# A change to a kernel

A Trainium2 kernel in raw Bass. Each change is traced through the code before it is run; then its result is given, and at the end why.

## The inputs

From the reference program:

~~~python
kernel_name = 'mk_lm_tower_d1_tok_ids2048_r4_0e961c'
~~~

The reference program's inputs, by name, type and shape:

~~~text
x: int32 [2, 1024]
L0_tok_emb_table: float32 [128, 512]
L0_tok_norm_weight: float32 [512]
L0_tok_proj_weight: float32 [512, 512]
L0_attn_wq: float32 [512, 512]
L0_attn_wk: float32 [512, 128]
L0_attn_wv: float32 [512, 128]
L0_attn_wo: float32 [512, 512]
L0_ffn_w_gate: float32 [2048, 512]
L0_ffn_w_up: float32 [2048, 512]
L0_ffn_w_down: float32 [512, 2048]
~~~

## The kernel

This version passes the check below. Parts that the changes do not touch are left out, as marked.

~~~python
import concourse.bass as bass
from concourse import mybir
from contextlib import ExitStack
ALU = mybir.AluOpType
ACT = mybir.ActivationFunctionType
AX = mybir.AxisListType
F32 = mybir.dt.float32
# ... lines 8 to 14 stand in the diff
HID = 2048
TOK = B * SEQ
DC = D // P
HC = HID // P
TILES = TOK // P
BLK = 256
TPB = BLK // P
BLOCKS = TOK // BLK
# ... lines 23 to 28 left out
CH = 1024
NCH = 24
SHIFT = 3 * CH
# ... lines 32 to 35 left out
POOL_HALVES = tuple(i for i in range(FIRST_HALVES, NCH) if i % 2 == 0)
EPS_RMS, EPS_LN = 1e-6, 1e-5
# ... lines 38 to 43 stand in the diff
YT_SLOT = (12, 20)
FIRST_SLOTS = dict(wo=(19, 21), ln=(21, 21), xhat=(21, 21), xn=(22, 23), fetch=(21, 22), m=(23, 3))
# ... lines 46 to 54 stand in the diff
    ctx = ExitStack()
    with ctx:
# ... lines 57 to 60 left out
        wbuf = sb("ffn_weights", 2 * NCH * CH + SHIFT, F16)
        gated = sb("gated_split", 2 * HC * BLK, F16)
        gth, gtl = (gated[:, i * HC * BLK:(i + 1) * HC * BLK].rearrange("p (j n) -> p j n", j=HC) for i in (0, 1))
        Wo = sb("wo_split", 2 * DC * D, F16)
        Woh, Wol = (Wo[:, i * DC * D:(i + 1) * DC * D].rearrange("p (c n) -> p c n", c=DC) for i in (0, 1))
        act = sb("xnT_and_h1", 2 * 4096 + 4 * 1024, F16)
        xTh, xTl = ([act[:, b * 2048 + i * 1024:b * 2048 + (i + 1) * 1024].rearrange("p (c n) -> p c n", c=DC)
# ... lines 68 to 80 left out
        ident = sb("ident", P, F32)
# ... lines 82 to 87 left out
        ag, g2, th = ([agth[:, (2 * i + j) * BLK:(2 * i + j + 1) * BLK] for j in (0, 1)] for i in (0, 1, 2))
# ... lines 89 to 91 left out
        sc = sb("scales", 64, F32)
        pm = sb("part_max", 64, F32)
        idx = sb("indices", 3 * TILES, I32)
        idx_x, idx_l, idx_g = (idx[:, i * TILES:(i + 1) * TILES] for i in range(3))
# ... lines 96 to 99 left out
        def half(i, h):
            return wbuf[:, i * 2 * CH + h * CH:i * 2 * CH + (h + 1) * CH]
        def gu_w(j, up, c, h):
            return half(j, h)[:, up * 512 + c * P:up * 512 + (c + 1) * P]
        def dn_w(j, h):
            return half(16 + j // 2, h)[:, (j % 2) * D:(j % 2 + 1) * D]
        outs = [wbuf[:, NCH * 2 * CH + i * 1024:NCH * 2 * CH + (i + 1) * 1024].bitcast(F32) for i in range(2)]
        g32 = gated[:, :].bitcast(F32)
        t_proj = g32[:, 0:2048].rearrange("p (k n) -> p k n", k=DC)
        t_projc = g32[:, 2048:4096].rearrange("p (k n) -> p k n", k=DC)
        L0 = g32[:, 0:4096]
        a32 = act[:, :].bitcast(F32)
        t_w = a32[:, 0:3072].rearrange("p (k n) -> p k n", k=DC)
# ... lines 113 to 118 stand in the diff
        t_row = WT[:, 0:3072]
        t_q = WT[:, 0:2048]
# ... lines 121 to 132 left out
        t_junk = raw_pair(9).bitcast(F16)
        t_sq = raw_pair(8).bitcast(F16)
        t_diag32 = agth[:, 0:P]
# ... lines 136 to 145 left out
        t_xl = q0f[:, 1250:1266]
        t_xg = q0f[:, 1266:1282]
        t_ri = q0f[:, 1282:1298].bitcast(I32)
        t_rhi = q0f[:, 1298:1314].bitcast(I32)
        t_rlo = q0f[:, 1314:1330].bitcast(I32)
# ... lines 151 to 153 left out
        ps = ctx.enter_context(nc.psum_tensor("banks", [P, 8 * 512], F32))
        bank = [ps[:, i * 512:(i + 1) * 512] for i in range(8)]
        bank16 = [b.bitcast(F16) for b in bank]
        f_bank = bank[0:3]
        b_Q, b_S, b_PV, b_tail = bank16[3], bank[4:6], bank[6], bank[7]
        def tail(t):
            return f_bank[0] if t == 0 else b_tail
        x_in, emb_in, embT_in, nw_in, w_in, wo_in = (sem(n) for n in ("x_in", "emb_in", "embT_in", "nw_in", "wqkv_in", "wo_in"))
        proj_in = [sem(f"proj{i}_in") for i in range(DC)]
        ffn_in = [sem(f"ffn_pair{i}_in") for i in range(12)]
# ... lines 164 to 172 stand in the diff
        rows_in, mL_in, mG_in = ([sem(f"{n}{k}_in") for k in range(TPB)] for n in ("token_rows", "local_max", "group_max"))
        m_rdy, mstep = sem("m_ready"), sem("m_step")
# ... lines 175 to 186 left out
        s_q, s_k, s_v, s_wo, s_g, s_u, s_d = (col(8 + i) for i in range(7))
        r_q, r_k, r_v = (col(16 + i) for i in range(3))
        c_exp, c_vo, c_tanh, c_gu, c_out, c_a = (col(20 + i) for i in range(6))
        POWQ, POWV, POWWO, POWG, POWD = 40, 42, 43, 44, 47
        def pw(i):
            return sc[:, i:i + 1]
        block = ctx.enter_context(nc.Block())
        @block.sync
        def _(sp):
            sp.dma_start(idx_x, x_col).then_inc(x_in, 16)
            sp.dma_start(e_embT.rearrange("p (k u) -> p k u", k=DC), embT).then_inc(embT_in, 16)
            sp.dma_start(t_nw, nw).then_inc(nw_in, 16)
            for k in range(DC):
                sp.dma_start(t_proj[:, k, :], projT[k * P:(k + 1) * P, :]).then_inc(proj_in[k], 16)
            sp.dma_start(e_emb, emb).then_inc(emb_in, 16)
            sp.dma_start(t_w, wqkv).then_inc(w_in, 16)
            def load_pair(i):
                sp.dma_start(raw_pair(i), ffn_w[i]).then_inc(ffn_in[i], 16)
# ... lines 205 to 214 stand in the diff
            for i in range(8):
                load_pair(i)
            write_table(0)
            for k in range(TPB):
                for landed in (rows_in[k], mL_in[k], mG_in[k]):
                    sp.wait_ge(landed, 16)
            sp.wait_ge(tab["gu_sq"], 16)
            load_pair(8)
            load_pair(9)
            sp.wait_ge(tab["seen_mm"], 1)
            load_pair(10)
            sp.wait_ge(tab["wo_lo"], 1)
            load_pair(11)
            write_table(1)
            for t in range(TILES):
                sp.wait_ge(fin_rdy, t + 1)
                sp.dma_start(out[t * P:(t + 1) * P, :], outs[t % 2]).then_inc(stored[t % 2], 16)
            for k in range(TPB):
                sp.wait_ge(stored[k], 16 * BLOCKS)
        @block.gpsimd
        def _(pool):
            g = nc.gpsimd
# ... lines 237 to 242 stand in the diff
            pool.wait_ge(consts, 3)
            g.affine_select(out=t_tri[:, 0:512], in_=t_tri[:, 0:512], compare_op=ALU.is_ge, fill=0.0, base=0,
# ... lines 245 to 247 left out
            g.affine_select(out=ident[:, :], in_=ident[:, :], compare_op=ALU.not_equal, fill=1.0, base=0,
                            pattern=[[-1, P]], channel_multiplier=1).then_inc(consts, 1)
            g.memset(t_q, 0.0).then_inc(tab["zeroed"], 1)
            g.memset(t_kst, 0.0)
            kst = t_kst.rearrange("p (g c) -> p g c", g=KV)
            g.memset(Va3[:, :, 2 * HD:PVW], 1.0).then_inc(tab["zeroed"], 1)
            pool.wait_ge(tab["zeroed"], 2)
            g.memset(kst[:, :, MROW:MROW + 2], ONE_K).then_inc(tab["zeroed"], 1)
            for kk in (KstA[:, :], KstB[:, :], *KbA):
                g.memset(kk, 0.0)
# ... lines 258 to 265 stand in the diff
                    pool.wait_ge(h1_rdy, t - TPB + 1)
# ... lines 267 to 292 stand in the diff
                pool.wait_ge(ffn_in[i // 2], 16)
                if i == 16:
                    pool.wait_ge(tab["dn_scaled"], 1)
# ... lines 296 to 298 left out
            def phase(n, att, ffn, m):
                at = FIRST_SLOTS if n == 0 else LATER_SLOTS
                for s in range(SLOTS):
                    if ffn and 1 <= s <= HC:
# ... lines 303 to 305 left out
                        g.tensor_tensor(gtl[:, j, :], g2[j % 2], gth[:, j, :], ALU.subtract).then_inc(gt_lo, 1)
                    if att and 1 <= s <= UPB:
                        V = n * UPB + s - 1
                        pool.wait_ge(wt_hi, V + 1)
                        g.tensor_tensor(WTl[V % RING], E[V % RING][:, :], WTh[V % RING], ALU.subtract).then_inc(wt_lo, 1)
                    if att and 5 <= s < UPB + 5 and s % 2 == 1:
# ... lines 312 to 319 left out
                        g.tensor_tensor(yv, pv[:, :, 0:HD], pv[:, :, HD:2 * HD], ALU.add).then_inc(num_rdy, 1)
# ... lines 321 to 325 left out
                    for k in range(TPB):
                        t = n * TPB + k
                        if att and s == at["fetch"][k] and t + TPB < TILES:
                            if t + TPB == TILES // B:
                                pool.wait_ge(g_out[1], 16)
                                for i in range(4):
                                    pool.wait_ge(l_out[1][i], 16)
                            fetch_rows(t + TPB)
                            fetch_max(t + TPB)
                    if n == 1:
# ... lines 336 to 344 stand in the diff
            phase(BLOCKS, False, True, BLOCKS - 1)
        @block.scalar
        def _(actq):
            a = nc.scalar
            for k in range(DC):
                actq.wait_ge(proj_in[k], 16)
                a.activation(t_junk[:, 512 * k:512 * (k + 1)], t_proj[:, k, :], ACT.Copy, scale=-1.0 / D,
                             accum_out=t_pmean[:, k:k + 1]).then_inc(tab["pmean"], 1)
            actq.wait_ge(emb_in, 16)
            a.activation(t_junk[:, 2048:2560], e_emb, ACT.Square, accum_out=st[:, 0:1]).then_inc(tab["ssq"], 1)
            for i in range(4):
                actq.wait_ge(tab["counts"], i + 1)
                a.activation(cT[:, i * 512:(i + 1) * 512], bank[i], ACT.Copy, scale=C_UP).then_inc(tab["counts_ev"], 1)
# ... lines 358 to 365 stand in the diff
                actq.wait_ge(ffn_in[i], 16)
                src = raw_pair(i).rearrange("p (c m n) -> p m c n", c=2, m=2)
                for m in range(2):
                    u = 2 * i + m
                    if u >= 2:
                        actq.wait_ge(tab["gu_sq"], u - 1)
# ... lines 372 to 379 stand in the diff
            actq.wait_ge(tab["zeroed"], 4)
            kv3 = bank[6][:, 0:256].rearrange("p (i g d) -> p i g d", i=2, d=HD)
# ... lines 382 to 408 stand in the diff
                if i == 0:
                    actq.wait_ge(tab["gu_scaled"], 1)
                    for b in range(B):
                        actq.wait_ge(g_out[b], 16)
                if i == 16:
                    actq.wait_ge(tab["dn_scaled"], 1)
                if i >= 2:
                    actq.wait_ge(split_lo, i - 1)
                last = a.activation(half(i, 0)[:, 0:512], raw(i)[:, 0:512], ACT.Copy, scale=s_g if i < 16 else s_d)
                if i not in POOL_HALVES:
                    last = a.activation(half(i, 0)[:, 512:1024], raw(i)[:, 512:1024], ACT.Copy, scale=s_u if i < 16 else s_d)
                last.then_inc(split_hi, 1)
            def phase(n, att, ffn, m):
                at = FIRST_SLOTS if n == 0 else LATER_SLOTS
                for s in range(SLOTS):
                    if ffn and 1 <= s <= HC:
                        j = s - 1
                        i = m * HC + j
                        actq.wait_ge(gu_rdy, i + 1)
                        if i > 1:
                            actq.wait_ge(a_rdy, i - 1)
                        a.activation(th[j % 2], f_bank[j % 3][:, 0:BLK], ACT.Tanh, scale=c_tanh).then_inc(th_rdy, 1)
                    if att and s < UPB:
                        V = n * UPB + s
                        actq.wait_ge(scores, V + 1)
                        if V >= RING:
                            actq.wait_ge(wt_lo, V - RING + 1)
                        a.activation(E[V % RING][:, :], b_S[V % 2], ACT.Exp, scale=c_exp).then_inc(exp_done, 1)
                    if ffn and 1 <= s <= HC:
                        j = s - 1
                        actq.wait_ge(g2_rdy, m * HC + j + 1)
                        a.activation(gth[:, j, :], g2[j % 2], ACT.Copy).then_inc(gt_hi, 1)
                    if att and 1 <= s <= UPB:
                        V = n * UPB + s - 1
                        actq.wait_ge(w_rdy, V + 1)
                        if V >= RING:
                            actq.wait_ge(pv_rdy, V - RING + 1)
                        a.activation(WTh[V % RING], E[V % RING][:, :], ACT.Copy).then_inc(wt_hi, 1)
                    if att and 4 <= s < UPB + 4 and s % 2 == 0:
                        i = (s - 4) // 2
                        k, gp = divmod(i, 4)
                        actq.wait_ge(pv_rdy, n * UPB + 2 * i + 2)
                        t = n * TPB + k
                        if gp == 0 and t >= TPB:
                            actq.wait_ge(y_rdy, t - TPB + 1)
                        w = 2 * REP * PVW
                        a.activation(PVs[k][:, gp * w:(gp + 1) * w], b_PV[:, 0:w], ACT.Copy).then_inc(pv_ev, 1)
                    for k in range(TPB):
                        t = n * TPB + k
                        if att and s == YT_SLOT[k]:
                            actq.wait_ge(yt_rdy, t + 1)
                            if t > 0:
                                actq.wait_ge(wo_rdy, t)
                            a.activation(yT[:, 0:D], tail(t), ACT.Copy).then_inc(yt_hi, 1)
                        if att and s == at["xn"][k]:
                            actq.wait_ge(xt_rdy, t + 1)
                            if t == 0:
                                actq.wait_ge(tab["groups"], 2)
                                for i in range(4):
                                    actq.wait_ge(l_out[1][i], 16)
                            if n >= 2:
                                actq.wait_ge(gu_rdy, (n - 1) * HC)
                            a.activation(xTh[n % 2][:, :, k * P:(k + 1) * P], tail(t).rearrange("p (c n) -> p c n", c=DC),
                                         ACT.Copy, scale=X_UP).then_inc(xt_hi, 1)
# ... lines 473 to 483 left out
        def _(dve):
            v = nc.vector
            steps = [0]
            def link(ins):
                steps[0] += 1
                ins.then_inc(vstep, 1)
                dve.wait_ge(vstep, steps[0])
            def rsqrt(half_x, y0, tmp):
                link(v.tensor_scalar(tmp.bitcast(I32), half_x.bitcast(I32), 1, None, ALU.logical_shift_right))
                link(v.tensor_scalar(y0.bitcast(I32), tmp.bitcast(I32), -1.0, RSQRT_MAGIC, ALU.mult, ALU.add))
                for _ in range(NEWTON):
                    link(v.scalar_tensor_tensor(tmp, y0, y0, half_x, ALU.mult, ALU.mult))
                    link(v.scalar_tensor_tensor(y0, tmp, 1.5, y0, ALU.subtract, ALU.mult))
            def rsqrt_pair(half_x, y0, tmp):
                for k in range(2):
                    last = v.tensor_scalar(tmp[k].bitcast(I32), half_x[k].bitcast(I32), 1, None, ALU.logical_shift_right)
                link(last)
                for k in range(2):
                    last = v.tensor_scalar(y0[k].bitcast(I32), tmp[k].bitcast(I32), -1.0, RSQRT_MAGIC, ALU.mult, ALU.add)
                link(last)
                for _ in range(NEWTON):
                    for k in range(2):
                        last = v.scalar_tensor_tensor(tmp[k], y0[k], y0[k], half_x[k], ALU.mult, ALU.mult)
                    link(last)
# ... lines 508 to 521 stand in the diff
                link(v.tensor_scalar(d.bitcast(I32), d.bitcast(I32), 0x7F800000, None, ALU.bitwise_and))
                link(v.reciprocal(sc[:, 60:60 + n], d))
            dve.wait_ge(x_in, 16)
            link(v.tensor_copy(t_xc, idx_x))
            dve.wait_ge(consts, 3)
            v.tensor_tensor(t_on.rearrange("p (t u) -> p t u", t=TILES),
                            t_iota_r.unsqueeze(1).broadcast_to([P, TILES, VOCAB]),
                            t_xc.unsqueeze(2).broadcast_to([P, TILES, VOCAB]), ALU.is_equal).then_inc(tab["onehot"], 1)
            dve.wait_ge(embT_in, 16)
            dve.wait_ge(nw_in, 16)
            v.tensor_tensor(t_eT, t_eT, t_nw.unsqueeze(2).broadcast_to([P, DC, VOCAB]), ALU.mult).then_inc(tab["eT"], 1)
            for k in range(DC):
                dve.wait_ge(tab["pmean"], k + 1)
                v.tensor_scalar(t_projc[:, k, :], t_proj[:, k, :], t_pmean[:, k:k + 1], None, ALU.add).then_inc(tab["projc"], 1)
            link(v.tensor_scalar(t_u256, t_u256, -1.0 / 256.0, None, ALU.mult))
            v.tensor_scalar(t_xg, t_xc, 8.0, None, ALU.mult)
            dve.wait_ge(consts, 6)
            v.tensor_scalar(t_uneg, id16[:, :], t_u256, None, ALU.mult)
# ... lines 540 to 548 stand in the diff
            for b in range(B):
                last = v.tensor_scalar(t_diag[:, b * P:(b + 1) * P], id16[:, :], t_rank[:, b:b + 1], None, ALU.mult)
            link(last)
            v.tensor_scalar(st[:, 25:26], t_u256, 1.0, None, ALU.mult).then_inc(tab["diag"], 1)
            dve.wait_ge(tab["p"], 1)
            link(v.bn_stats(st[:, 8:14], bank[4]))
            link(v.bn_aggr(st[:, 14:16], st[:, 8:14]))
            mean, var = st[:, 14:15], st[:, 15:16]
            v.tensor_scalar(st[:, 20:21], var, 0.5, None, ALU.mult)
            link(v.scalar_tensor_tensor(st[:, 16:17], mean, mean, var, ALU.mult, ALU.add))
# ... lines 559 to 574 stand in the diff
            link(last)
# ... lines 576 to 597 stand in the diff
                o = (1 - b) * 1024
                dve.wait_ge(tab["kb"], b + 1)
                v.tensor_copy(KbA[b][0:64, :], ps[0:64, o:o + 1024]).then_inc(tab["kb_ev"], 1)
                v.tensor_copy(KbB[b][64:128, :], ps[64:128, o:o + 1024]).then_inc(tab["kb_ev"], 1)
            key_table(0)
# ... lines 603 to 611 stand in the diff
                dve.wait_ge(tab["s_tab"], b + 1)
                v.tensor_copy(L[:, 0], S[:, 0]).then_inc(tab["scan"], 1)
# ... lines 614 to 621 stand in the diff
                link(v.memset(G[:, 0, :], NEG))
                dve.wait_ge(tab["scan"], 16 * b + 16)
                for j in range(1, 8):
                    last = v.tensor_tensor(G[:, j, :], G[:, j - 1, :], L[:, 15, j - 1, :], ALU.max)
# ... lines 626 to 654 stand in the diff
                if i in POOL_HALVES:
                    dve.wait_ge(split_hi_up, POOL_HALVES.index(i) + 1)
                if i > 0:
                    dve.wait_ge(split_lo, i)
                if i < 16:
                    v.scalar_tensor_tensor(half(i, 1)[:, 0:512], raw(i)[:, 0:512], s_g, half(i, 0)[:, 0:512],
                                           ALU.mult, ALU.subtract)
                    v.scalar_tensor_tensor(half(i, 1)[:, 512:1024], raw(i)[:, 512:1024], s_u, half(i, 0)[:, 512:1024],
                                           ALU.mult, ALU.subtract).then_inc(split_lo, 1)
                else:
                    v.scalar_tensor_tensor(half(i, 1), raw(i), s_d, half(i, 0), ALU.mult, ALU.subtract).then_inc(split_lo, 1)
            def place_max(t):
# ... lines 667 to 677 left out
                v.scalar_tensor_tensor(at[:, :, :, MROW + 1], mm, -1.0 / ONE_K, at[:, :, :, MROW], ALU.mult,
                                       ALU.subtract).then_inc(m_rdy, 1)
# ... lines 680 to 685 left out
            def store_rows(t):
# ... lines 687 to 690 left out
                v.scalar_tensor_tensor(outs[k], f_bank[1 + k], c_out, h1[t % 4], ALU.mult, ALU.add).then_inc(fin_rdy, 1)
            def phase(n, att, ffn, m):
                at = FIRST_SLOTS if n == 0 else LATER_SLOTS
                for s in range(SLOTS):
# ... lines 695 to 698 left out
                    if ffn and 1 <= s <= HC:
# ... lines 700 to 702 left out
                        v.scalar_tensor_tensor(ag[j % 2], th[j % 2], 1.0, f_bank[j % 3][:, 0:BLK], ALU.add,
                                               ALU.mult).then_inc(a_rdy, 1)
# ... lines 705 to 711 stand in the diff
                        t = n * TPB + s // UPT
# ... lines 713 to 716 left out
                    if att and 5 <= s < UPB + 5 and s % 2 == 1:
# ... lines 718 to 723 left out
                        v.reciprocal(rden[k][:, 8 * i:8 * i + 8], PVs[k][:, i * w:(i + 1) * w]
                                     .rearrange("p (h c) -> p h c", c=PVW)[:, :, 2 * HD]).then_inc(rd_rdy, 1)
                    for k in range(TPB):
                        t = n * TPB + k
                        if att and s == YT_SLOT[k]:
                            dve.wait_ge(yt_hi, t + 1)
                            v.tensor_tensor(yT[:, D:2 * D], tail(t), yT[:, 0:D], ALU.subtract).then_inc(yt_lo, 1)
                        if att and s == at["ln"][k]:
                            dve.wait_ge(wo_rdy, t + 1)
                            if t == 0:
                                for i in range(4):
                                    dve.wait_ge(l_out[1][i], 16)
                            if t >= 4:
                                dve.wait_ge(fin_rdy, t - 3)
                            v.scalar_tensor_tensor(h1[t % 4], tail(t), c_vo, h0g[k], ALU.mult, ALU.add).then_inc(h1_rdy, 1)
# ... lines 739 to 748 left out
                        if att and s == at["xn"][k]:
                            dve.wait_ge(xt_hi, t + 1)
                            v.scalar_tensor_tensor(xTl[n % 2][:, :, k * P:(k + 1) * P], tail(t).rearrange("p (c n) -> p c n", c=DC),
                                                   X_UP, xTh[n % 2][:, :, k * P:(k + 1) * P], ALU.mult, ALU.subtract).then_inc(xt_lo, 1)
# ... lines 753 to 763 left out
                    if n == 1:
                        for i in SPLIT_NEXT.get(s - 1, ()):
# ... lines 766 to 772 stand in the diff
                    if n == 0 and s == DN_SCALE_SLOT:
# ... lines 774 to 780 left out
            store_rows(TILES - 1)
        @block.tensor
        def _(pe):
            t = nc.tensor
            on = t_on.rearrange("p (t u) -> p t u", t=TILES)
# ... lines 786 to 788 left out
            for q in range(4):
                b, top = divmod(q, 2)
                for e in range(4 * (top + 1)):
                    src = on[:, b * per + e, :]
# ... lines 793 to 799 left out
            for k in range(DC):
                pe.wait_ge(proj_in[k], 16)
                last = t.matmul(bank[4], t_eT[:, k, :], t_proj[:, k, :], start=k == 0, stop=k == DC - 1)
            last.then_inc(tab["p"], 1)
            for m in range(DC):
                for k in range(DC):
                    if m == 0:
                        pe.wait_ge(tab["projc"], k + 1)
                    last = t.matmul(bank[5][:, m * P:(m + 1) * P], t_projc[:, k, m * P:(m + 1) * P], t_eT[:, k, :],
                                    start=k == 0, stop=k == DC - 1)
# ... lines 810 to 815 stand in the diff
            pe.wait_ge(tab["diag"], 1)
            for b in range(B):
                o = bank[0][:, b * P:(b + 1) * P]
# ... lines 819 to 821 left out
            pe.wait_ge(w_in, 16)
            pe.wait_ge(tab["pcT_ev"], 1)
# ... lines 824 to 829 stand in the diff
            pe.wait_ge(tab["kl"], 1)
# ... lines 831 to 834 left out
            def key_tables(b):
                for g in range(KV):
                    o = ps[:, (1 - b) * 1024 + g * P:(1 - b) * 1024 + (g + 1) * P]
                    for a in range(2):
                        last = t.matmul(o[a * STK:(a + 1) * STK], t_kst[:, g * STK:(g + 1) * STK], t_perm[:, b * P:(b + 1) * P],
# ... lines 840 to 847 stand in the diff
                    last = t.transpose(bank16[6 + i][:, p * P:(p + 1) * P], t_q[:, (8 * i + p) * P:(8 * i + p + 1) * P], id16[:, :])
                last.then_inc(tab["qT"], 1)
            pe.wait_ge(tab["index"], 1)
# ... lines 851 to 862 left out
            pe.wait_ge(tab["h0"], 1)
# ... lines 864 to 869 left out
            pe.wait_ge(tab["scan"], 16)
            for q in range(8):
# ... lines 872 to 877 stand in the diff
                if V > 0:
# ... lines 879 to 905 left out
            def phase(n, att, ffn, m):
                at = FIRST_SLOTS if n == 0 else LATER_SLOTS
                for s in range(SLOTS):
# ... lines 909 to 914 left out
                    for k in range(TPB):
# ... lines 916 to 923 left out
                        if att and s == at["wo"][k]:
                            pe.wait_ge(yt_lo, tl + 1)
                            if tl == 0:
                                pe.wait_ge(tab["wo_lo"], 1)
                            for c in range(DC):
                                yh, yl = (yT[:, i * D + c * P:i * D + (c + 1) * P] for i in (0, 1))
                                t.matmul(tail(tl), yh, Woh[:, c, :], start=c == 0, stop=False)
                                t.matmul(tail(tl), yh, Wol[:, c, :], start=False, stop=False)
                                last = t.matmul(tail(tl), yl, Woh[:, c, :], start=False, stop=c == DC - 1)
                            last.then_inc(wo_rdy, 1)
                        if att and s == at["xn"][k]:
                            pe.wait_ge(xn_rdy, tl + 1)
                            for c in range(DC):
                                last = t.transpose(tail(tl)[:, c * P:(c + 1) * P], xn[:, c * P:(c + 1) * P], ident[:, :])
# ... lines 938 to 944 stand in the diff
                        for u in range(*GRAM[s]):
# ... lines 946 to 948 left out
                            last = t.matmul(f_bank[2][:, 0:P], w, w, start=u == 0, stop=u == 63)
                        if s == max(GRAM):
                            last.then_inc(tab["gram"], 1)
                    if ffn and s < HC:
                        i = m * HC + s
                        if s == 0:
                            pe.wait_ge(xt_lo, m * TPB + TPB)
# ... lines 956 to 962 stand in the diff
                            pe.wait_ge(g2_rdy, i - 2)
                        if m == 0:
                            pe.wait_ge(split_lo, s + 1)
                        for up in range(2):
                            o = f_bank[s % 3][:, up * BLK:(up + 1) * BLK]
                            for c in range(DC):
# ... lines 969 to 971 left out
                                last = t.matmul(o, wl, xTh[m % 2][:, c, :], start=False, stop=c == DC - 1)
# ... lines 973 to 1031 left out
~~~

## The check

Each version is built for the chip and then run in the instruction-level simulator with its race detector on. The run must end, and the outputs must be finite and agree with the reference within bounds. A version can fail by a data race, a semaphore race, a deadlock, NaN or inf, wrong values, a read of memory that it has not written, or a refusal by the build. The simulator fills memory that was never written with NaN and refuses most reads of bytes that still belong to an earlier tile.

## Change 1, to the kernel above

~~~diff
--- before.py
+++ after.py
@@ -8,7 +8,6 @@
 F16 = mybir.dt.float16
 I32 = mybir.dt.int32
 U32 = mybir.dt.uint32
-ABSMAX = bass.bass_isa.ReduceOp.max
 P = 128
 B, SEQ, VOCAB, D = 2, 1024, 128, 512
 HEADS, KV, HD = 32, 8, 16
@@ -38,6 +37,7 @@
 NEG = -3.0e38
 X_UP = 2.0 ** 11
 C_UP = 32.0
+QKV_UP = 512.0
 ONE_K = 2.0 ** 14
 SEEN_MAX = 1.5
 TINY = 1e-30
@@ -46,9 +46,11 @@
 LATER_SLOTS = dict(wo=(13, 21), ln=(14, 21), xhat=(15, 21), xn=(16, 23), fetch=(18, 22), m=(22, 3))
 SPLIT_FIRST = {17: (0,), 19: (1, 2), 22: (3, 4)}
 SPLIT_NEXT = {**{s: (s + 5,) for s in range(17)}, 17: (22, 23)}
-FILL = {0: 3, 1: 3, 2: 3, 3: 2, 4: 2, 5: 2, 19: 4, 20: 4, 21: 8, 22: 8}
+FILL = {2: 3, 3: 2, 4: 2, 5: 2, 19: 4, 20: 4, 21: 8, 22: 8}
 GRAM = {s: (6 * (s - 6), min(64, 6 * (s - 5))) for s in range(6, 17)}
-DN_BOUND_SLOT, DN_RED_SLOT, DN_SCALE_SLOT = 18, 20, 22
+DN_BOUND_SLOT, DN_SUM_SLOT, DN_SCALE_SLOT = 18, 20, 22
+GU_SCALE_SLOT, GROUPS_SLOT = 1, 3
+PIECES = ((0, 5), (5, 10), (10, 14), (14, 16))
 RSQRT_MAGIC = float(0x5F3759DF - (1 << 22) - (1 << 31))
 NEWTON = 3
 def lm_block(nc, x_col, embT, emb, nw, projT, wqkv, wo, ffn_w, out, tok_tab, l_tab0, l_tab1, g_tab0, g_tab1):
@@ -113,6 +115,7 @@
         L1 = a32[:, 0:4096]
         t_wo = raw_pair(11)
         gpre = wbuf[:, 0:1024].bitcast(F32)
+        ones32 = act[:, 8192:8192 + 2 * P].bitcast(F32)
         e_emb, e_embT, e_pcT = (E[i][:, :] for i in range(3))
         t_eT = e_embT.rearrange("p (k u) -> p k u", k=DC)
         t_pcT = e_pcT.rearrange("p (k u) -> p k u", k=DC)
@@ -164,9 +167,10 @@
         consts, vstep = sem("consts"), sem("vector_step")
         tab = {n: sem("tab_" + n) for n in (
             "onehot", "counts", "counts_ev", "ssq", "pmean", "projc", "eT", "p", "pcT", "pcT_ev", "kv", "qm", "cols",
-            "h0", "kh", "vh", "kl", "vl", "qh", "qlow", "zeroed", "bounds", "reduced", "scaled", "wo_hi", "wo_lo", "nseen", "diag",
+            "h0", "kh", "vh", "kl", "vl", "qh", "qlow", "zeroed", "ones", "qkv_sq", "qkv_sum", "wo_sq", "wo_sum", "scaled",
+            "wo_hi", "wo_lo", "nseen", "diag",
             "key", "perm", "seen_mm", "index", "kn", "kn_ev", "kb", "kb_ev", "qT", "qT_ev", "s_tab", "scan", "groups",
-            "gu_sq", "gu_max", "gu_red", "gu_scaled", "gram", "dn_max", "dn_red", "dn_scaled", "xidx")}
+            "gu_sq", "gu_sum", "gu_scaled", "gram", "dn_diag", "dn_sum", "dn_scaled")}
         tok_out, g_out = sem("token_table_written"), [sem(f"group_table{b}_written") for b in range(2)]
         l_out = [[sem(f"local_table{b}_{i}_written") for i in range(4)] for b in range(2)]
         split_hi, split_hi_up, split_lo = sem("split_hi"), sem("split_hi_up"), sem("split_lo")
@@ -205,10 +209,9 @@
             def write_table(b):
                 l_dram = (l_tab0, l_tab1)[b].rearrange("(x r) h -> x (r h)", x=P)
                 g_dram = (g_tab0, g_tab1)[b].rearrange("(x j) h -> x (j h)", x=P)
-                for i in range(4):
-                    sp.wait_ge(tab["scan"], 16 * b + 4 * i + 4)
-                    sp.dma_start(l_dram[:, i * 1024:(i + 1) * 1024],
-                                 (L0, L1)[b][:, i * 1024:(i + 1) * 1024]).then_inc(l_out[b][i], 16)
+                for i, (lo, hi) in enumerate(PIECES):
+                    sp.wait_ge(tab["scan"], 16 * b + hi)
+                    sp.dma_start(l_dram[:, lo * 256:hi * 256], (L0, L1)[b][:, lo * 256:hi * 256]).then_inc(l_out[b][i], 16)
                 sp.wait_ge(tab["groups"], b + 1)
                 sp.dma_start(g_dram, gpre[:, b * 256:(b + 1) * 256]).then_inc(g_out[b], 16)
             sp.dma_start(t_wo, wo).then_inc(wo_in, 16)
@@ -237,6 +240,7 @@
             g.iota(t_iota_r, [[1, P]], base=0, channel_multiplier=0, allow_small_or_imprecise_dtypes=True)
             g.iota(t_u256, [[1, 1]], base=0, channel_multiplier=1, allow_small_or_imprecise_dtypes=True).then_inc(consts, 1)
             g.memset(t_tri, 1.0)
+            g.memset(ones32, 1.0).then_inc(tab["ones"], 1)
             g.memset(ident[:, :], 0.0)
             g.memset(id16[:, :], 0.0).then_inc(consts, 1)
             g.memset(t_one1, 1.0).then_inc(consts, 1)
@@ -258,8 +262,6 @@
             for kk in KbB:
                 last = g.memset(kk, 0.0)
             last.then_inc(tab["zeroed"], 1)
-            pool.wait_ge(tab["bounds"], 3)
-            g.partition_all_reduce(pm[:, 36:40], pm[:, 32:36], P, ABSMAX).then_inc(tab["reduced"], 1)
             def fetch_rows(t):
                 k = t % TPB
                 if t >= TPB:
@@ -267,26 +269,31 @@
                 g.indirect_dma_start(out=QG[k][:, :].bitcast(F32), out_offset=None, in_=tok_tab,
                                      in_offset=bass.IndirectOffsetOnAxis(ap=idx_x[:, t:t + 1].bitcast(U32), axis=0)
                                      ).then_inc(rows_in[k], 16)
-            def fetch_max(t):
+            def fetch_local(t):
                 k = t % TPB
-                if t >= TPB:
-                    pool.wait_ge(m_rdy, t - TPB + 1)
                 g.indirect_dma_start(out=mL[k][:, :], out_offset=None, in_=(l_tab0, l_tab1)[t * P // SEQ],
                                      in_offset=bass.IndirectOffsetOnAxis(ap=idx_l[:, t:t + 1].bitcast(U32), axis=0)
                                      ).then_inc(mL_in[k], 16)
+            def fetch_group(t):
+                k = t % TPB
                 g.indirect_dma_start(out=mG[k][:, :], out_offset=None, in_=(g_tab0, g_tab1)[t * P // SEQ],
                                      in_offset=bass.IndirectOffsetOnAxis(ap=idx_g[:, t:t + 1].bitcast(U32), axis=0)
                                      ).then_inc(mG_in[k], 16)
-            pool.wait_ge(tab["gu_max"], 1)
-            g.partition_all_reduce(pm[:, 44:46], pm[:, 40:42], P, ABSMAX).then_inc(tab["gu_red"], 1)
+            def fetch_max(t):
+                pool.wait_ge(m_rdy, t - TPB + 1)
+                fetch_local(t)
+                fetch_group(t)
             pool.wait_ge(tok_out, 16)
             pool.wait_ge(tab["index"], 1)
+            pool.wait_ge(tab["kb"], 2)
             fetch_rows(0)
             for i in range(4):
                 pool.wait_ge(l_out[0][i], 16)
+            fetch_local(0)
             pool.wait_ge(g_out[0], 16)
-            fetch_max(0)
-            fetch_max(1)
+            fetch_group(0)
+            fetch_local(1)
+            fetch_group(1)
             pool.wait_ge(tab["s_tab"], 2)
             fetch_rows(1)
             def split_high(i):
@@ -336,9 +343,6 @@
                         for i in SPLIT_NEXT.get(s, ()):
                             if i in POOL_HALVES:
                                 split_high(i)
-                    if n == 0 and s == DN_RED_SLOT:
-                        pool.wait_ge(tab["dn_max"], 1)
-                        g.partition_all_reduce(pm[:, 51:52], pm[:, 50:51], P, ABSMAX).then_inc(tab["dn_red"], 1)
             phase(0, True, False, 0)
             for n in range(1, BLOCKS):
                 phase(n, True, True, n - 1)
@@ -358,8 +362,10 @@
                 a.activation(t_seen[:, i * 512:(i + 1) * 512], bank[i], ACT.Sign,
                              accum_out=t_nseen[:, i:i + 1]).then_inc(tab["nseen"], 1)
             actq.wait_ge(w_in, 16)
-            a.activation(t_junk[:, 2560:3072].rearrange("p (k n) -> p k n", k=DC), t_w[:, :, 128:256], ACT.Square,
-                         accum_out=pm[:, 34:35]).then_inc(tab["bounds"], 1)
+            for i, (lo, hi) in enumerate(((256, 768), (0, 128), (128, 256))):
+                a.activation((act[:, 8448:8448 + 2048], t_junk[:, 2560:3072], t_junk[:, 3072:3584])[i]
+                             .rearrange("p (k n) -> p k n", k=DC), t_w[:, :, lo:hi], ACT.Square,
+                             accum_out=pm[:, 32 + i:33 + i]).then_inc(tab["qkv_sq"], 1)
             actq.wait_ge(tab["pcT"], 1)
             a.activation(e_pcT, bank[5], ACT.Copy).then_inc(tab["pcT_ev"], 1)
             def squares(i):
@@ -372,8 +378,7 @@
                     a.activation(t_sq[:, (2 + u % 2) * CH:(3 + u % 2) * CH].rearrange("p (c n) -> p c n", c=2), src[:, m],
                                  ACT.Square, accum_out=pm[:, u:u + 1]).then_inc(tab["gu_sq"], 1)
             actq.wait_ge(wo_in, 16)
-            a.activation(t_sq[:, 0:2 * CH], t_wo, ACT.Square, accum_out=pm[:, 35:36]).then_inc(tab["bounds"], 1)
-            squares(0)
+            a.activation(t_sq[:, 0:2 * CH], t_wo, ACT.Square, accum_out=pm[:, 35:36]).then_inc(tab["wo_sq"], 1)
             kst = t_kst.rearrange("p (g c d) -> p g c d", g=KV, d=HD)
             actq.wait_ge(tab["kv"], 1)
             actq.wait_ge(tab["cols"], 1)
@@ -382,27 +387,27 @@
             for c in (0, 2):
                 a.activation(kst[:, :, c, :], kv3[:, 0], ACT.Copy, scale=r_k).then_inc(tab["kh"], 1)
             a.activation(Va3[:, :, 0:HD], kv3[:, 1], ACT.Copy, scale=r_v).then_inc(tab["vh"], 1)
+            squares(0)
             qt = t_q.rearrange("p (h c d) -> p h c d", h=HEADS, d=HD)
             actq.wait_ge(tab["qm"], 1)
             q3 = bank[7].rearrange("p (h d) -> p h d", d=HD)
-            for c in (0, 1):
-                a.activation(qt[:, :, c, :], q3, ACT.Copy, scale=r_q).then_inc(tab["qh"], 1)
+            a.activation(qt[:, :, 0, :], q3, ACT.Copy, scale=r_q).then_inc(tab["qh"], 1)
+            actq.wait_ge(tab["qh"], 1)
+            a.activation(qt[:, :, 1, :], qt[:, :, 0, :], ACT.Copy).then_inc(tab["qh"], 1)
             a.activation(t_h0, bank[4], ACT.Copy, scale=c_a).then_inc(tab["h0"], 1)
-            squares(1)
             actq.wait_ge(tab["h0"], 1)
+            actq.wait_ge(tab["qh"], 2)
             actq.wait_ge(tab["qlow"], 1)
             a.dma_start(tok_tab, t_row.bitcast(F32)).then_inc(tok_out, 16)
             actq.wait_ge(tab["qT"], 1)
             a.activation(t_QT[:, 0:1024], bank16[6], ACT.Copy).then_inc(tab["qT_ev"], 1)
-            actq.wait_ge(tab["scaled"], 1)
-            a.activation(Wo[:, 0:DC * D], t_wo, ACT.Copy, scale=s_wo).then_inc(tab["wo_hi"], 1)
             actq.wait_ge(tab["kn"], 1)
             a.activation(KstA[0:64, :], bank16[5][0:64, :], ACT.Copy).then_inc(tab["kn_ev"], 1)
             actq.wait_ge(tab["kn_ev"], 1)
             a.activation(KstB[64:128, :], bank16[5][64:128, :], ACT.Copy).then_inc(tab["kn_ev"], 1)
-            for i in range(2, 5):
-                squares(i)
-            for i in range(5, 8):
+            actq.wait_ge(tab["scaled"], 1)
+            a.activation(Wo[:, 0:DC * D], t_wo, ACT.Copy, scale=s_wo).then_inc(tab["wo_hi"], 1)
+            for i in range(1, 8):
                 squares(i)
             def split_high(i):
                 actq.wait_ge(ffn_in[i // 2], 16)
@@ -508,14 +513,9 @@
                     for k in range(2):
                         last = v.scalar_tensor_tensor(y0[k], tmp[k], 1.5, y0[k], ALU.subtract, ALU.mult)
                     link(last)
-            def powers(dst, src, n):
-                link(v.tensor_scalar(sc[:, 52:52 + n], pm[:, src:src + n], TINY, None, ALU.max))
-                link(v.tensor_scalar(sc[:, dst:dst + n].bitcast(I32), sc[:, 52:52 + n].bitcast(I32),
-                                     0x7F800000, None, ALU.bitwise_and))
-                link(v.reciprocal(sc[:, 56:56 + n], sc[:, dst:dst + n]))
-            def root_powers(dst, src, n):
+            def root_powers(dst, bound, n):
                 d = sc[:, dst:dst + n]
-                link(v.tensor_scalar(sc[:, 52:52 + n], pm[:, src:src + n], TINY, None, ALU.max))
+                link(v.tensor_scalar(sc[:, 52:52 + n], bound, TINY, None, ALU.max))
                 link(v.tensor_scalar(d.bitcast(I32), sc[:, 52:52 + n].bitcast(I32), 1, 0x7FC00000,
                                      ALU.logical_shift_right, ALU.bitwise_and))
                 link(v.tensor_scalar(d.bitcast(I32), d.bitcast(I32), float(127 << 22), None, ALU.add))
@@ -540,9 +540,6 @@
             link(v.tensor_scalar(t_xl, t_xc, 128.0, None, ALU.mult))
             dve.wait_ge(tab["ssq"], 1)
             link(v.tensor_scalar(st[:, 2:3], st[:, 0:1], 0.5 * EPS_RMS / D, 0.5 * EPS_RMS * EPS_RMS, ALU.mult, ALU.add))
-            dve.wait_ge(w_in, 16)
-            v.tensor_reduce(pm[:, 32:33], t_w[:, :, 256:768], AX.XY, ALU.max, apply_absolute_value=True)
-            v.tensor_reduce(pm[:, 33:34], t_w[:, :, 0:128], AX.XY, ALU.max, apply_absolute_value=True).then_inc(tab["bounds"], 1)
             dve.wait_ge(tab["nseen"], 4)
             link(v.tensor_reduce(t_rank, t_nseen.rearrange("p (b c) -> p b c", b=B), AX.X, ALU.add))
             v.tensor_scalar(t_key, t_rank, t_u256, None, ALU.add)
@@ -559,16 +556,18 @@
             link(v.tensor_scalar(st[:, 17:18], st[:, 16:17], 0.5, st[:, 2:3], ALU.mult, ALU.add))
             link(v.scalar_tensor_tensor(st[:, 21:22], st[:, 17:18], EPS_LN, st[:, 20:21], ALU.mult, ALU.add))
             rsqrt_pair((st[:, 17:18], st[:, 21:22]), (c_a, st[:, 24:25]), (st[:, 19:20], st[:, 23:24]))
-            dve.wait_ge(tab["reduced"], 1)
-            powers(POWQ, 36, 2)
-            root_powers(POWV, 38, 2)
-            v.tensor_scalar(sc[:, 8:10], sc[:, 56:58], 4.0, None, ALU.mult)
-            v.tensor_scalar(s_wo, sc[:, 61:62], 2.0 ** 14, None, ALU.mult)
-            link(v.tensor_scalar(s_v, sc[:, 60:61], 32.0, None, ALU.mult))
+            dve.wait_ge(tab["qkv_sum"], 1)
+            root_powers(POWQ, bank[2][:, 0:3], 3)
+            link(v.tensor_scalar(sc[:, 8:11], sc[:, 60:63], QKV_UP, None, ALU.mult))
             v.tensor_scalar(sc[:, 16:19], sc[:, 8:11], st[:, 24:25], None, ALU.mult).then_inc(tab["cols"], 1)
-            v.tensor_scalar(c_exp, pw(POWQ), pw(POWQ + 1), 2.0 ** -6, ALU.mult, ALU.mult)
-            v.tensor_scalar(c_vo, pw(POWV), pw(POWWO), 2.0 ** -19, ALU.mult, ALU.mult).then_inc(tab["scaled"], 1)
-            dve.wait_ge(tab["cols"], 1)
+            v.tensor_scalar(c_exp, pw(POWQ), pw(POWQ + 1), 0.25 / QKV_UP ** 2, ALU.mult, ALU.mult)
+            dve.wait_ge(tab["seen_mm"], 1)
+            link(v.tensor_scalar(t_ri, bank[1][:, 0:TILES], 1.0, None, ALU.subtract))
+            v.tensor_scalar(t_rhi, t_ri, 4, None, ALU.logical_shift_right)
+            link(v.tensor_scalar(t_rlo, t_ri, 15, 3, ALU.bitwise_and, ALU.logical_shift_left))
+            v.tensor_tensor(idx_g, t_rhi, t_xg, ALU.add)
+            link(v.tensor_tensor(t_xl, t_rlo, t_xl, ALU.add))
+            v.tensor_tensor(idx_l, t_rhi, t_xl, ALU.add).then_inc(tab["index"], 1)
             dve.wait_ge(tab["key"], 1)
             for b in range(B):
                 last = v.tensor_scalar(t_cmp[:, b * P:(b + 1) * P], bank[0][:, b * P:(b + 1) * P], t_key[:, b:b + 1], None, ALU.is_gt)
@@ -576,22 +575,19 @@
             link(v.tensor_reduce(t_rank, t_cmp.rearrange("p (b u) -> p b u", b=B), AX.X, ALU.add))
             for b in range(B):
                 v.tensor_scalar(t_perm[:, b * P:(b + 1) * P], t_iota_r, t_rank[:, b:b + 1], None, ALU.is_equal).then_inc(tab["perm"], 1)
-            dve.wait_ge(tab["seen_mm"], 1)
-            link(v.tensor_scalar(t_ri, bank[1][:, 0:TILES], 1.0, None, ALU.subtract))
-            v.tensor_scalar(t_rhi, t_ri, 4, None, ALU.logical_shift_right)
-            link(v.tensor_scalar(t_rlo, t_ri, 15, 3, ALU.bitwise_and, ALU.logical_shift_left))
-            v.tensor_tensor(idx_g, t_rhi, t_xg, ALU.add)
-            link(v.tensor_tensor(t_xl, t_rlo, t_xl, ALU.add))
-            v.tensor_tensor(idx_l, t_rhi, t_xl, ALU.add).then_inc(tab["index"], 1)
             kst = t_kst.rearrange("p (g c d) -> p g c d", g=KV, d=HD)
             kv3 = bank[6][:, 0:256].rearrange("p (i g d) -> p i g d", i=2, d=HD)
             dve.wait_ge(tab["kh"], 2)
             dve.wait_ge(tab["vh"], 1)
             v.scalar_tensor_tensor(kst[:, :, 1, :], kv3[:, 0], r_k, kst[:, :, 0, :], ALU.mult, ALU.subtract).then_inc(tab["kl"], 1)
             v.scalar_tensor_tensor(Va3[:, :, HD:2 * HD], kv3[:, 1], r_v, Va3[:, :, 0:HD], ALU.mult, ALU.subtract).then_inc(tab["vl"], 1)
+            dve.wait_ge(tab["wo_sum"], 1)
+            root_powers(POWWO, bank[2][:, 64:65], 1)
+            v.tensor_scalar(s_wo, sc[:, 60:61], 2.0 ** 14, None, ALU.mult)
+            v.tensor_scalar(c_vo, pw(POWV), pw(POWWO), 2.0 ** -14 / QKV_UP, ALU.mult, ALU.mult).then_inc(tab["scaled"], 1)
             qt = t_q.rearrange("p (h c d) -> p h c d", h=HEADS, d=HD)
             q3 = bank[7].rearrange("p (h d) -> p h d", d=HD)
-            dve.wait_ge(tab["qh"], 2)
+            dve.wait_ge(tab["qh"], 1)
             v.scalar_tensor_tensor(qt[:, :, 2, :], q3, r_q, qt[:, :, 0, :], ALU.mult, ALU.subtract).then_inc(tab["qlow"], 1)
             dve.wait_ge(tab["zeroed"], 4)
             def key_table(b):
@@ -603,9 +599,6 @@
             dve.wait_ge(tab["qT"], 2)
             v.tensor_copy(t_QT[:, 1024:2048], bank16[7]).then_inc(tab["qT_ev"], 1)
             key_table(1)
-            dve.wait_ge(tab["wo_hi"], 1)
-            v.scalar_tensor_tensor(Wo[:, DC * D:2 * DC * D], t_wo, s_wo, Wo[:, 0:DC * D], ALU.mult,
-                                   ALU.subtract).then_inc(tab["wo_lo"], 1)
             def scan(b):
                 L = (L0, L1)[b].rearrange("p (i j h) -> p i j h", i=16, j=8)
                 S = ps[:, :].rearrange("p (h j i) -> p i j h", h=HEADS, j=8)
@@ -614,8 +607,6 @@
                 for i in range(1, 16):
                     dve.wait_ge(tab["scan"], 16 * b + i)
                     v.tensor_tensor(L[:, i], S[:, i], L[:, i - 1], ALU.max).then_inc(tab["scan"], 1)
-                    if b == 1 and i == 6:
-                        weight_scales()
             def prefix_groups(b):
                 L = (L0, L1)[b].rearrange("p (i j h) -> p i j h", i=16, j=8)
                 G = gpre[:, b * 256:(b + 1) * 256].rearrange("p (j h) -> p j h", j=8)
@@ -626,29 +617,30 @@
                     if j < 7:
                         link(last)
                 last.then_inc(tab["groups"], 1)
-            def weight_bounds():
-                dve.wait_ge(tab["gu_sq"], 16)
-                v.tensor_reduce(pm[:, 40:42], pm[:, 0:16].rearrange("p (i m) -> p m i", m=2), AX.X,
-                                ALU.max).then_inc(tab["gu_max"], 1)
+            def wo_low():
+                dve.wait_ge(tab["wo_hi"], 1)
+                v.scalar_tensor_tensor(Wo[:, DC * D:2 * DC * D], t_wo, s_wo, Wo[:, 0:DC * D], ALU.mult,
+                                       ALU.subtract).then_inc(tab["wo_lo"], 1)
             def weight_scales():
-                dve.wait_ge(tab["gu_red"], 1)
-                root_powers(POWG, 44, 2)
+                dve.wait_ge(tab["gu_sum"], 1)
+                link(v.tensor_reduce(pm[:, 44:46], f_bank[1][:, 0:16].rearrange("p (i m) -> p m i", m=2), AX.X, ALU.max))
+                root_powers(POWG, pm[:, 44:46], 2)
                 v.tensor_scalar(sc[:, 12:14], sc[:, 60:62], 2.0 ** 14, None, ALU.mult)
                 v.tensor_scalar(c_tanh, pw(POWG), 2.0 ** -26, None, ALU.mult)
                 v.tensor_scalar(c_gu, pw(POWG), pw(POWG + 1), None, ALU.mult).then_inc(tab["gu_scaled"], 1)
                 dve.wait_ge(tab["gu_scaled"], 1)
             def down_bound():
                 dve.wait_ge(tab["gram"], 1)
-                link(v.tensor_tensor(t_diag32, f_bank[2][:, 0:P], ident[:, :], ALU.mult))
-                v.tensor_reduce(pm[:, 50:51], t_diag32, AX.X, ALU.max).then_inc(tab["dn_max"], 1)
+                v.tensor_tensor(t_diag32, f_bank[2][:, 0:P], ident[:, :], ALU.mult).then_inc(tab["dn_diag"], 1)
             def down_scale():
-                dve.wait_ge(tab["dn_red"], 1)
-                root_powers(POWD, 51, 1)
+                dve.wait_ge(tab["dn_sum"], 1)
+                link(v.tensor_reduce(pm[:, 50:51], f_bank[2][:, P:2 * P], AX.X, ALU.max))
+                root_powers(POWD, pm[:, 50:51], 1)
                 v.tensor_scalar(s_d, sc[:, 60:61], 2.0 ** 14, None, ALU.mult)
-                v.tensor_scalar(c_out, c_gu, pw(POWD), 2.0 ** -11, ALU.mult, ALU.mult).then_inc(tab["dn_scaled"], 1)
+                v.tensor_scalar(c_out, c_gu, pw(POWD), 2.0 ** -18, ALU.mult, ALU.mult).then_inc(tab["dn_scaled"], 1)
             scan(0)
             prefix_groups(0)
-            weight_bounds()
+            wo_low()
             scan(1)
             def split_low(i):
                 dve.wait_ge(split_hi, i + 1)
@@ -705,7 +697,7 @@
                         dve.wait_ge(a_rdy, i + 1)
                         if i > 1:
                             dve.wait_ge(gt_lo, i - 1)
-                        v.scalar_tensor_tensor(g2[j % 2], f_bank[j % 3][:, BLK:2 * BLK], 2.0 ** -54, ag[j % 2],
+                        v.scalar_tensor_tensor(g2[j % 2], f_bank[j % 3][:, BLK:2 * BLK], 2.0 ** -47, ag[j % 2],
                                                ALU.mult, ALU.mult).then_inc(g2_rdy, 1)
                     if att and s < UPB:
                         V = n * UPB + s
@@ -766,7 +758,9 @@
                             split_low(i)
                     if n == 0 and s == 0:
                         place_max(1)
-                    if n == 0 and s == 2:
+                    if n == 0 and s == GU_SCALE_SLOT:
+                        weight_scales()
+                    if n == 0 and s == GROUPS_SLOT:
                         prefix_groups(1)
                     if n == 0 and s == DN_BOUND_SLOT:
                         down_bound()
@@ -810,6 +804,9 @@
             last.then_inc(tab["pcT"], 1)
             pe.wait_ge(tab["counts_ev"], 4)
             pe.wait_ge(tab["nseen"], 4)
+            pe.wait_ge(tab["qkv_sq"], 3)
+            pe.wait_ge(tab["ones"], 1)
+            t.matmul(bank[2][:, 0:3], ones32, pm[:, 32:35], start=True, stop=True).then_inc(tab["qkv_sum"], 1)
             for tl in range(TILES):
                 last = t.matmul(bank[1][:, tl:tl + 1], t_seen[:, tl * P:(tl + 1) * P], t_one1, start=True, stop=True)
             last.then_inc(tab["seen_mm"], 1)
@@ -824,6 +821,9 @@
             for m in range(DC):
                 last = t.matmul(bank[6][:, 0:256], t_pcT[:, m, :], t_w[:, m, 0:256], start=m == 0, stop=m == DC - 1)
             last.then_inc(tab["kv"], 1)
+            pe.wait_ge(tab["wo_sq"], 1)
+            pe.wait_ge(tab["cols"], 1)
+            t.matmul(bank[2][:, 64:65], ones32, pm[:, 35:36], start=True, stop=True).then_inc(tab["wo_sum"], 1)
             for m in range(DC):
                 last = t.matmul(bank[7], t_pcT[:, m, :], t_w[:, m, 256:768], start=m == 0, stop=m == DC - 1)
             last.then_inc(tab["qm"], 1)
@@ -840,8 +840,10 @@
                                         start=True, stop=True)
                 last.then_inc(tab["kb"], 1)
             pe.wait_ge(tab["perm"], 2)
+            pe.wait_ge(tab["scaled"], 1)
             key_tables(0)
             pe.wait_ge(tab["vl"], 1)
+            pe.wait_ge(tab["qh"], 2)
             pe.wait_ge(tab["qlow"], 1)
             for i in range(2):
                 for p in range(8):
@@ -872,6 +874,8 @@
                 last = score_bank(1, q)
             last.then_inc(tab["s_tab"], 1)
             pe.wait_ge(tab["scan"], 32)
+            pe.wait_ge(tab["gu_sq"], 16)
+            t.matmul(f_bank[1][:, 0:16], ones32, pm[:, 0:16], start=True, stop=True).then_inc(tab["gu_sum"], 1)
             def turn(V):
                 tl, gr = divmod(V, UPT)
                 pe.wait_ge(m_rdy, tl + 1)
@@ -938,7 +942,12 @@
                             last.then_inc(xt_rdy, 1)
                     if att and s == 23 and n + 1 < BLOCKS:
                         turn((n + 1) * UPB)
+                    if n == 0 and s == DN_SUM_SLOT:
+                        pe.wait_ge(tab["dn_diag"], 1)
+                        t.matmul(f_bank[2][:, P:2 * P], ones32, t_diag32, start=True, stop=True).then_inc(tab["dn_sum"], 1)
                     if n == 0:
+                        if s == GU_SCALE_SLOT + 1:
+                            pe.wait_ge(tab["gu_scaled"], 1)
                         for _ in range(FILL.get(s, 0)):
                             t.matmul(f_bank[1], id16[:, :], cT[:, 0:512], start=True, stop=True)
                     if n == 0 and s in GRAM:
@@ -956,7 +965,7 @@
                             if m > 0:
                                 pe.wait_ge(g2_rdy, i)
                         if s == 2 and m == 0:
-                            pe.wait_ge(tab["dn_max"], 1)
+                            pe.wait_ge(tab["dn_scaled"], 1)
                         if s in (1, 2) and m > 0:
                             pe.wait_ge(fin_rdy, (m - 1) * TPB + s)
                         if s >= 3:
~~~

### Trace

1. The diff in order.
 - `ABSMAX` goes; `QKV_UP`, `GU_SCALE_SLOT`=1, `GROUPS_SLOT`=3, `DN_SUM_SLOT`=20 and `PIECES` come; FILL loses slots 0 and 1.
 - `ones32` is an fp32 view of `act[:, 8192:8448]`, filled by the pool engine.
 - New semaphores: ones, qkv_sq, qkv_sum, wo_sq, wo_sum, gu_sum, dn_diag, dn_sum.
 - Table pieces become uneven. `fetch_max` is divided, and a wait on kb 2 is added.
 - Scalar: three qkv squares (one output in `act[:, 8448:10496]`); the wo square; squares reordered; second q copy from SBUF; `wo_hi` later.
 - Vector: bounds come from bank[2] and f_bank[1:3]; index moves before the permutation; wo_low, weight_scales and prefix_groups(1) move; constants change.
 - Tensor: four matmuls against `ones32`, and new waits.

2. Can the early chain deadlock? PE publishes pcT, then waits qkv_sq 3. Scalar reaches the squares after nseen and w_in, before it waits for pcT, so it closes. PE then gives qkv_sum, seen_mm, key and kv, and waits wo_sq 1 and cols 1. Of these, cols needs only qkv_sum on the vector queue. Scalar gives wo_sq before waiting for kv. PE next gives wo_sum and qm and waits kl. Vector gives kl after kh 2 and vh 1, which need kv, cols and zeroed 4. Vector then waits wo_sum, already issued, and publishes scaled. PE waits scaled before `key_tables(0)`. No cycle appears in the printed lines.

3. Bank 2 accesses. Scalar Sign reads of banks 0 to 3 end at nseen 4, before `bank[2][:, 0:3]` is written. Vector reads that through `root_powers`, whose first op is linked, before cols. PE writes `bank[2][:, 64:65]` only after cols. Vector reads it before scaled, and `key_tables(0)` writes at column 1024, bank 2, after scaled. The Trainium skill's PSUM page says a start clears bits, not data, and that different engines must be kept apart per bank and quadrant; both hold.

4. Scales. Columns 0, 1, 2 are q (256:768), k (0:128), v (128:256). `root_powers(POWQ, ..., 3)` fills sc 40:43, including POWV=42, and sc 60:63. `sc[:, 8:11]` gets s_q, s_k, s_v. `c_exp` was (1/16)(1/4); it is now 0.25/512². `c_vo` was 2^-19 with V scaled by 32; it is now 2^-14/512. Both match. FFN: 2^-47 raises g2 by 2^7 and 2^-18 lowers `c_out` by 2^7. The 128-partition sum makes root bounds larger by about 11 each for gate and up, about 2^7 together, so g2 keeps its range. The down bound sums a diagonal matrix by columns, giving its entries again on each partition; its max is the old value. V is bounded by about sqrt(512)·512·2 = 23170, inside fp16.

5. Does the early q low part collide? The second high copy reads `qt[:, :, 0, :]`, not bank 7, after qh 1. Vector's qlow reads the same slice and writes slice 2. PE and the table DMA wait qh 2 and qlow. Closed. Removing the vector wait on cols does not expose r_k: kh 2 comes from scalar after cols.

6. Index before permutation: scratch `t_ri` to `t_rlo` sits in q0f. `fetch_rows(0)` now waits index and kb 2. kb 2 follows perm 2, hence the vector's t_key, t_cmp and t_rank reads. That closes reuse, as far as printed.

7. Pieces: (0,5),(5,10),(10,14),(14,16) cover 16 rows of 256 columns, 4096 in all; piece 0 waits 16b+5, the last 16b+16. Counts per semaphore stay 16. Group and local fetches each wait for their tables. Pool's wait for `m_rdy` with t<2 was absent before too, because of its guard.

8. f_bank[1] for gu_sum: PE waits scan 32 and gu_sq 16, writes columns 0:16, and vector reads at slot 1. PE's first FILL is slot 2, after gu_scaled. Closed. f_bank[2]: vector reads Gram columns at slot 18, dn_diag releases PE at slot 20, vector reads 128:256 at slot 22, and PE reuses the bank only after dn_scaled. Closed. `t_diag32` is read by PE before dn_sum, and the first ag write is in phase 1.

9. Who owns the bytes of `ones32` through its last read? `act` has 2*4096 + 4*1024 = 12288 fp16 columns and is named "xnT_and_h1". L1 covers fp16 columns 0:8192, so scan(1) leaves `ones32` intact. The x pieces end at 4096. The tail 4*1024 equals four h1 tiles of 512 fp32, matching `h1[t % 4]`. The h1 definition is left out, but this size and name put h1[0] at 8192:9216, over `ones32` at 8192:8448. The `l_out[1]` wait before h1 could instead hint at h1 inside L1; the printed lines do not settle that.

10. Under that layout, is the last `ones32` read ordered before the first h1 write? In phase 0 PE does at slot 19 the wo matmuls for k=0 and `then_inc(wo_rdy, 1)`, reaching 1. At slot 20 PE waits dn_diag and reads `ones32` for dn_sum. wo for k=1 is at slot 21. Vector at slot 21, k=0, does `dve.wait_ge(wo_rdy, t + 1)`, value 1, already met at slot 19, then l_out[1], then writes h1[0]. Vector's slot 20 wait is yt_hi 2, fed by transposes in PE's k loop before the dn_sum block. The wait on dn_sum is in `down_scale` at slot 22, after the write. No printed semaphore orders the pair. Neither would a wait on a completion before slot 20. Even where timing separates them, the race detector would see a PE read and a vector write unordered.

11. The junk output in `act[:, 8448:10496]` is scalar-only scratch at setup; h1 writes come far later, after scalar's wo_hi and subsequent products. The Pool memset of `ones32` precedes all and is covered by ones 1. Both are quiet.

12. Weighing: waits, banks, scales and indices close. The remaining exposure is the constant block placed where the h1 tiles appear to live, read at slot 20 and overwritten at slot 21 under wo_rdy 1. The forecast is a data race on SBUF, with real uncertainty because the address of h1 is not printed.

Verdict before the run: it fails with a data race (chance of passing: 49 in 100).

### Result

The version passed the check. It also gave the right result on a Trainium2 chip.

## Why change 1 passed

A near version failed with a data race:

~~~text
PsumBankConflict: PSUM bank conflict (core 0): DVE READ(banks) and the earlier Activation READ(banks) both use PSUM bank 7, partitions 0-31, and nothing orders them: the earlier instruction is Activation instruction #25 and engine DVE is only synchronized with Activation instructions through #24.
Prior Instruction I-1313 : ACT Activation out=[dt.float16@weights_split_set+16:[[3072, 128], [64, 32], [1, 16]]] in=[dt.float32@banks_set+3584:[[4096, 128], [1, 512]], 0, dt.float32@scales_set+16:[[64, 128], [1, 1]], 0] func=ActivationFunctionType.Copy  update:S[tab_qh]++1
[cut]
~~~

From that version to this one (the hunks that bear on the fault; 3 others are left out):

~~~diff
--- before.py
+++ after.py
@@ -388,11 +388,12 @@
                 a.activation(kst[:, :, c, :], kv3[:, 0], ACT.Copy, scale=r_k).then_inc(tab["kh"], 1)
             a.activation(Va3[:, :, 0:HD], kv3[:, 1], ACT.Copy, scale=r_v).then_inc(tab["vh"], 1)
+            squares(0)
             qt = t_q.rearrange("p (h c d) -> p h c d", h=HEADS, d=HD)
             actq.wait_ge(tab["qm"], 1)
             q3 = bank[7].rearrange("p (h d) -> p h d", d=HD)
-            for c in (0, 1):
-                a.activation(qt[:, :, c, :], q3, ACT.Copy, scale=r_q).then_inc(tab["qh"], 1)
+            a.activation(qt[:, :, 0, :], q3, ACT.Copy, scale=r_q).then_inc(tab["qh"], 1)
+            actq.wait_ge(tab["qh"], 1)
+            a.activation(qt[:, :, 1, :], qt[:, :, 0, :], ACT.Copy).then_inc(tab["qh"], 1)
             a.activation(t_h0, bank[4], ACT.Copy, scale=c_a).then_inc(tab["h0"], 1)
-            squares(1)
             actq.wait_ge(tab["h0"], 1)
             actq.wait_ge(tab["qh"], 2)
~~~

The place most likely to break is bank 7. The vector queue now waits only `dve.wait_ge(tab["qh"], 1)` before its qlow instruction reads `q3`. In the starting kernel it waited for 2, so both scalar reads of the bank were over.

Here the first scalar copy reads `q3` and raises qh to 1. The second is `a.activation(qt[:, :, 1, :], qt[:, :, 0, :], ACT.Copy)`, behind `actq.wait_ge(tab["qh"], 1)`. Its source is SBUF, so no scalar read of bank 7 remains that can overlap the vector read. Slice 0 is only read by both engines; slices 1 and 2 are written separately. PE and the table DMA wait for qh 2 and qlow.

The near version looped both copies over `q3`. The message names the second one: output offset +16 is slice 1, and input `banks_set+3584` is bank 7. The vector engine was synchronized only through #24, and the copy is #25.

The rule is in the message and in the Trainium skill's PSUM page: two engines must not access one bank and quadrant at the same time, reads against reads included. There the wait for 1 covered only the first copy. This version also passed on the chip.

The trace in hindsight. Steps 9 and 10 went wrong. Step 9 placed h1[0] at fp16 columns 8192:9216 from the size `2 * 4096 + 4 * 1024` and the buffer's name. Step 10 then built a race with `ones32` on that guess, and step 12 made it the forecast.

The printed code pointed elsewhere. Before writing `h1[t % 4]` with t == 0, the vector queue runs `dve.wait_ge(l_out[1][i], 16)`. That wait guards L1, fp16 columns 0:8192. It would serve nothing for an h1 outside L1. The x pieces end at 4096, and four h1 tiles take 4096 fp16 columns, so 4096:8192 fits them exactly and clears `ones32` at 8192:8448. Step 9 mentioned this wait and set it aside. That h1 lies there is likely, not stated by any message.

Step 5 had closed the real risk correctly, by the SBUF source of the second copy, though it did not recognise it as the riskiest access. Step 4's factor of 2 is right: `root_powers` rounds the root down to a power of two, so the ratio can come close to 2.

To carry over. When a wait on a producer's count is lowered so that a second engine may read a PSUM bank earlier, check that no later access by the first engine, reads included, touches that bank and quadrant unordered against the second engine's read. Before calling an overlap of buffer views, see which buffer the printed waits ahead of the write protect.
